# A change to a kernel

A Trainium2 kernel in raw Bass. Each change is traced through the code before it is run; then its result is given, and at the end why.

## The inputs

From the reference program:

~~~python
kernel_name = 'mk_adj_resnorm_d1_adj_r2_ec7791'
_drawn_inputs = setup_inputs
def setup_inputs(seed: int=0):
    np.random.seed(seed)
    _w = jnp.asarray
    def _rec_inputs():
        import jax
        import jax.numpy as jnp
        _gk = jax.random.key(seed)
        x = -9.806e-05 + 1 * jax.random.normal(jax.random.fold_in(_gk, 1), (4096, 64), jnp.float32)
        _a = jax.random.bernoulli(jax.random.fold_in(_gk, 2), 0.000488281, (4096, 4096))
        adj = _a.astype(jnp.int32)
        return (x, adj)
    x, adj = _rec_inputs()
    def _L0_gnn_setup():
        import jax, jax.numpy as jnp
        import numpy as np
        ALPHA = 0.2
        NEG_BIG = -9000000000000000.0
        key = jax.random.key(seed)
        k1, k2, k3, k4, k5 = jax.random.split(key, 5)
        N, M, F_in, F_out = (4096, 4096, 64, 64)
        item_embs = jax.random.normal(k1, (N, F_in), dtype=jnp.float32)
        entity_embs = jax.random.normal(k2, (M, F_in), dtype=jnp.float32)
        adj = jax.random.randint(k3, (N, M), 0, 2, dtype=jnp.int32)
        W = jax.random.normal(k4, (F_in, F_out), dtype=jnp.float32)
        a = jax.random.normal(k5, (2 * F_out, 1), dtype=jnp.float32)
        return {'item_embs': item_embs, 'entity_embs': entity_embs, 'adj': adj, 'W': W, 'a': a}
    _L0_gnn_all = _L0_gnn_setup()
    _L0_gnn_in = {k: v for k, v in _L0_gnn_all.items() if k in ('entity_embs', 'W', 'a')}
    del _L0_gnn_all
    return {'x': x, 'adj': adj, 'L0_gnn_entity_embs': _L0_gnn_in['entity_embs'], 'L0_gnn_W': _L0_gnn_in['W'], 'L0_gnn_a': _L0_gnn_in['a']}
def setup_inputs(seed=0):
    import zlib
    import numpy as np
    out = dict(_drawn_inputs(seed))
    spreads = {}
    factors = {}
    for name, (base, spread) in spreads.items():
        noise = np.random.default_rng([zlib.crc32(name.encode()), seed]).standard_normal(out[name].shape)
        drawn = base * np.exp(spread * noise) if base else spread * noise
        out[name] = jnp.asarray(drawn.astype(out[name].dtype))
    for name, factor in factors.items():
        out[name] = (out[name] * factor).astype(out[name].dtype)
    return out
~~~

## The kernel

This version passes the check below.

~~~python
from contextlib import ExitStack
import concourse.bass as bass
from concourse import mybir
ALU = mybir.AluOpType
ACT = mybir.ActivationFunctionType
BF16 = mybir.dt.bfloat16
F32 = mybir.dt.float32
I32 = mybir.dt.int32
U16 = mybir.dt.uint16
AX_X = mybir.AxisListType.X
RMAX = bass.bass_isa.ReduceOp.max
P = 128
ALPHA = 0.2
EPS = 1e-5
WALL = 2.0 ** 90
LEVELS = 65000.0
WIDTHS = (512, 1024, 1024, 1024, 512)
def gat_layernorm(nc: bass.Bass, adj_t, x_t, x_rows, ent_t, ent_rows, w_t, a_cols, out):
    F, NJ = ent_t.shape
    NI = x_t.shape[1]
    WIDTH = WIDTHS
    BLOCKS, IB = len(WIDTH), max(WIDTH)
    START = [sum(WIDTH[:b]) for b in range(BLOCKS)]
    TILES = NJ // P
    PAIRS = TILES // 2
    CH = IB // P
    C_ALL = NI // P
    FE = F + 2
    BANK = 512
    BC = 4
    LAG = 3
    RING = PAIRS + LAG + 3
    AHEAD = 2
    PEEL = LAG + 7
    PR = 4
    with ExitStack() as ctx:
        def sb(name, shape, dt):
            return ctx.enter_context(nc.sbuf_tensor(name, shape, dt))
        def sem(name):
            return ctx.enter_context(nc.semaphore(name))
        aux = ctx.enter_context(nc.psum_tensor("aux", [P, 4 * BANK], F32))
        numer = [ctx.enter_context(nc.psum_tensor(f"numer{i}", [P, IB], F32)) for i in range(2)]
        adj_in = sb("adj_in", [P, 2, 2 * IB], I32)
        walls = sb("walls", [P, RING * 2 * IB], BF16)
        level = sb("level", [P, 2, IB], U16)
        top = sb("top", [P, 2, IB], U16)
        topf = sb("topf", [P, IB], F32)
        diag_a = topf[:, :].rearrange("p (c j) -> p c j", j=P)
        diag_b = sb("diag_b", [P, CH, P], F32)
        row_a = sb("row_a", [P, 2, IB], F32)
        row_b = sb("row_b", [P, 2, IB], F32)
        z = sb("z", [P, 4, IB], F32)
        masked = sb("masked", [P, 2, IB], F32)
        prob = sb("prob", [P, PR, IB], F32)
        ZR = 4
        ent = sb("ent", [P, TILES * FE], F32)
        ent3 = ent[:, :].rearrange("p (t f) -> p t f", f=FE)
        xr = sb("xr", [P, C_ALL, F], F32)
        numer_sb = sb("numer_sb", [P, IB], F32)
        ident = sb("ident", [P, P], F32)
        ones = sb("ones", [P, P], F32)
        wt = sb("wt", [F, F], F32)
        ac = sb("ac", [F, 2], F32)
        wa = sb("wa", [F, 2], F32)
        s2 = sb("s2", [P, TILES], F32)
        s2_08 = sb("s2_08", [P, TILES], F32)
        s2_02 = sb("s2_02", [P, TILES], F32)
        s2_lev = sb("s2_lev", [P, TILES], F32)
        s1 = sb("s1", [P, C_ALL], F32)
        ext = sb("ext", [P, 2], F32)
        gext = sb("gext", [P, 2], F32)
        sc = sb("sc", [P, 4], F32)
        q = sb("q", [P, CH], F32)
        mu = sb("mu", [P, CH], F32)
        sm = sb("sm", [P, CH], F32)
        mx = sb("mx", [P, CH], F32)
        col_a = sb("col_a", [P, CH], F32)
        col_b = sb("col_b", [P, CH], F32)
        bare = sb("bare", [P, C_ALL], F32)
        ent_sum = sb("ent_sum", [P, FE], F32)
        uniform = sb("uniform", [P, CH, FE], F32)
        rden = sb("rden", [P, CH], F32)
        h = sb("h", [P, CH, F], F32)
        neg = sb("neg", [P, CH, F], F32)
        eneg = neg
        y = sb("y", [P, CH, F], F32)
        sq = neg
        mean = sb("mean", [P, CH], F32)
        var = sb("var", [P, CH], F32)
        rstd = sb("rstd", [P, CH], F32)
        wall_col = sb("wall_col", [P, 1], F32)
        half = sb("half", [P, CH], F32)
        yout = neg
        tview = walls[:, (RING - 8) * 2 * IB:RING * 2 * IB].bitcast(F32)
        entT = tview[0:F, 0:NJ]
        xT = tview[0:F, NJ:NJ + NI]
        adj_loaded = [sem(f"adj_loaded{i}") for i in range(2)]
        w_loaded = sem("w_loaded")
        entT_loaded = sem("entT_loaded")
        xT_loaded = sem("xT_loaded")
        ent_loaded = sem("ent_loaded")
        x_loaded = sem("x_loaded")
        out_stored = sem("out_stored")
        ones_made = sem("ones_made")
        ident_zero = sem("ident_zero")
        ident_made = sem("ident_made")
        pad_made = sem("pad_made")
        wall_made = sem("wall_made")
        half_made = sem("half_made")
        wa_mm = sem("wa_mm")
        wa_made = sem("wa_made")
        s2_mm = sem("s2_mm")
        s1_mm = sem("s1_mm")
        sum_mm = sem("sum_mm")
        setup = sem("setup")
        ext_made = sem("ext_made")
        gext_made = sem("gext_made")
        sum_made = sem("sum_made")
        walls_made = sem("walls_made")
        level_made = sem("level_made")
        top_made = sem("top_made")
        z_made = sem("z_made")
        masked_made = sem("masked_made")
        prob_made = sem("prob_made")
        prob_used = sem("prob_used")
        topf_made = sem("topf_made")
        topT_made = sem("topT_made")
        col = sem("col")
        diag_made = sem("diag_made")
        rows_mm = sem("rows_mm")
        rows_made = sem("rows_made")
        numer_copied = sem("numer_copied")
        numerT_made = sem("numerT_made")
        uniform_made = sem("uniform_made")
        fin = sem("fin")
        eneg_made = sem("eneg_made")
        sq_made = sem("sq_made")
        rstd_made = sem("rstd_made")
        COLS = 7
        FINS = 13
        NEG_AT, Y_AT, VAR_AT = 5, 10, 12
        def slot(b, v, t=0, n=2):
            s = ((PAIRS * b + v) % RING) * (2 * IB)
            return walls[:, bass.ds(s + t * WIDTH[b], n * WIDTH[b])]
        def steps(eng, do):
            for k in range(BLOCKS + 2):
                for u in range(PEEL):
                    do(k, u)
                if k <= BLOCKS:
                    with eng.Fori(PEEL // 2, PAIRS // 2) as w:
                        do(k, w * 2)
                        do(k, w * 2 + 1, 1)
        def second(k, u, lag=LAG):
            early = isinstance(u, int) and u < lag
            b, v = (k - 2, u + PAIRS - lag) if early else (k - 1, u - lag)
            return (b, v) if 0 <= b < BLOCKS else None
        block = ctx.enter_context(nc.Block())
        @block.sync
        def _(sp):
            sp.dma_start(wt[:, :], w_t).then_inc(w_loaded, 16)
            sp.dma_start(ac[:, :], a_cols).then_inc(w_loaded, 16)
            sp.dma_start(entT, ent_t).then_inc(entT_loaded, 16)
            def load(k, u, odd):
                if not (k == 0 and isinstance(u, int) and u < 2):
                    sp.wait_ge(walls_made, PAIRS * k + u - 1)
                w = WIDTH[k]
                src = adj_t[NJ * START[k]:NJ * (START[k] + w)].rearrange("(v p m) -> v p m", p=P, m=2 * w)
                src = src[bass.ds(u, 1)].rearrange("v p m -> (v p) m")
                sp.dma_start(adj_in[:, odd, 0:2 * w], src).then_inc(adj_loaded[odd], 16)
            load(0, 0, 0)
            sp.dma_start(xT, x_t).then_inc(xT_loaded, 16)
            load(0, 1, 1)
            sp.dma_start(ent3[:, :, 0:F], ent_rows).then_inc(ent_loaded, 16)
            sp.dma_start(xr[:, :, :], x_rows).then_inc(x_loaded, 16)
            for k in range(BLOCKS + 2):
                if k < BLOCKS:
                    with sp.Fori(1 if k == 0 else 0, 3 * PAIRS // 8) as w:
                        load(k, w * 2, 0)
                        load(k, w * 2 + 1, 1)
                if k >= 2:
                    b = k - 2
                    sp.wait_ge(fin, FINS * (b + 1))
                    here = slice(START[b] // P, (START[b] + WIDTH[b]) // P)
                    sp.dma_start(out[:, here, :], yout[:, 0:WIDTH[b] // P, :]).then_inc(out_stored, 16)
                if k < BLOCKS:
                    with sp.Fori(3 * PAIRS // 8, PAIRS // 2) as w:
                        load(k, w * 2, 0)
                        load(k, w * 2 + 1, 1)
            sp.wait_ge(out_stored, 16 * BLOCKS)
        @block.scalar
        def _(act):
            def step(k, u, odd=None):
                odd = u % 2 if odd is None and isinstance(u, int) else (odd or 0)
                g = PAIRS * k + u
                if k < BLOCKS:
                    act.wait_ge(adj_loaded[odd], 16 * (PAIRS // 2 * k + 1) + 8 * (u - odd))
                    if k >= 2 or (k == 1 and not (isinstance(u, int) and u < RING - PAIRS)):
                        act.wait_ge(masked_made, 2 * (g - RING + 1))
                    nc.scalar.activation(slot(k, u), adj_in[:, odd, 0:2 * WIDTH[k]], ACT.Relu,
                                         bias=wall_col[:, :], scale=-WALL).then_inc(walls_made, 1)
                if second(k, u, LAG + AHEAD):
                    b, v = second(k, u, LAG + AHEAD)
                    place = 2 * ((odd + LAG + AHEAD) % 2)
                    for t in range(2):
                        n = TILES * b + 2 * v + t
                        act.wait_ge(masked_made, n + 1)
                        if not (b == 0 and isinstance(v, int) and v < PR // 2):
                            act.wait_ge(prob_used, n + 1 - PR)
                        nc.scalar.activation(prob[:, place + t, 0:WIDTH[b]], masked[:, t, 0:WIDTH[b]], ACT.Exp,
                                             bias=s2_02[:, bass.ds(2 * v + t, 1)]).then_inc(prob_made, 1)
                if 1 <= k <= BLOCKS and isinstance(u, int) and u == AHEAD + 1:
                    w = WIDTH[k - 1]
                    act.wait_ge(rows_mm, k)
                    nc.scalar.copy(row_a[:, (k - 1) % 2, 0:w], aux[:, 0:w]).then_inc(rows_made, 1)
                    nc.scalar.copy(row_b[:, (k - 1) % 2, 0:w], aux[:, IB:IB + w]).then_inc(rows_made, 1)
                if k >= 2 and isinstance(u, int):
                    b = k - 2
                    w, ch = WIDTH[b], WIDTH[b] // P
                    if u == LAG + AHEAD:
                        act.wait_ge(prob_used, TILES * (b + 1))
                        if b >= 1:
                            act.wait_ge(numerT_made, b)
                        nc.scalar.copy(numer_sb[0:FE, 0:w], numer[b % 2][0:FE, 0:w]).then_inc(numer_copied, 1)
                    if u == LAG + AHEAD + 2:
                        act.wait_ge(fin, FINS * b + NEG_AT)
                        nc.scalar.activation(eneg[:, 0:ch, :], neg[:, 0:ch, :], ACT.Exp).then_inc(eneg_made, 1)
                    if u == LAG + AHEAD + 3:
                        act.wait_ge(fin, FINS * b + Y_AT)
                        nc.scalar.activation(sq[:, 0:ch, :], y[:, 0:ch, :], ACT.Square).then_inc(sq_made, 1)
                if k == 0 and isinstance(u, int) and u == PEEL - 1:
                    act.wait_ge(s1_mm, 1)
            act.wait_ge(wall_made, 1)
            steps(act, step)
        @block.gpsimd
        def _(pool):
            nc.gpsimd.memset(ident[:, :], 0.0).then_inc(ident_zero, 1)
            pool.wait_ge(ident_zero, 1)
            nc.gpsimd.affine_select(out=ident[:, :], in_=ident[:, :], compare_op=ALU.not_equal, fill=1.0, base=0,
                                    pattern=[[-1, P]], channel_multiplier=1).then_inc(ident_made, 1)
            nc.gpsimd.memset(ent3[:, :, F:FE], 1.0).then_inc(pad_made, 1)
            nc.gpsimd.memset(half[:, :], -0.5).then_inc(half_made, 1)
            pool.wait_ge(ext_made, 2)
            nc.gpsimd.partition_all_reduce(gext[:, :], ext[:, :], P, RMAX).then_inc(gext_made, 1)
            def step(k, u, odd=None):
                odd = u % 2 if odd is None and isinstance(u, int) else (odd or 0)
                if k >= 2 and isinstance(u, int) and u == LAG:
                    b = k - 2
                    pool.wait_ge(sum_made, 1)
                    pool.wait_ge(col, COLS * (b + 1))
                    ch, c0 = WIDTH[b] // P, START[b] // P
                    nc.gpsimd.tensor_tensor(uniform[:, 0:ch, :],
                                            bare[:, c0:c0 + ch].unsqueeze(2).to_broadcast([P, ch, FE]),
                                            ent_sum[:, :].unsqueeze(1).to_broadcast([P, ch, FE]),
                                            ALU.mult).then_inc(uniform_made, 1)
                if second(k, u):
                    b, v = second(k, u)
                    for t in range(2):
                        n = TILES * b + 2 * v + t
                        pool.wait_ge(z_made, n + 1)
                        if not (b == 0 and isinstance(v, int) and v == 0):
                            pool.wait_ge(prob_made, n - 1)
                        nc.gpsimd.tensor_tensor(masked[:, t, 0:WIDTH[b]], z[:, 2 * ((odd + LAG) % 2) + t, 0:WIDTH[b]],
                                                slot(b, v, t, 1),
                                                ALU.subtract).then_inc(masked_made, 1)
                if k >= 2 and isinstance(u, int) and u == LAG + 4:
                    b = k - 2
                    pool.wait_ge(fin, FINS * b + VAR_AT)
                    ch = WIDTH[b] // P
                    nc.gpsimd.tensor_tensor(rstd[:, 0:ch], var[:, 0:ch], half[:, 0:ch], ALU.pow).then_inc(rstd_made, 1)
            steps(pool, step)
        @block.vector
        def _(dve):
            n_setup = [0]
            def link(ins):
                n_setup[0] += 1
                ins.then_inc(setup, 1)
                dve.wait_ge(setup, n_setup[0])
            nc.vector.memset(wall_col[:, :], WALL).then_inc(wall_made, 1)
            nc.vector.memset(ones[:, :], 1.0).then_inc(ones_made, 1)
            dve.wait_ge(wa_mm, 1)
            nc.vector.tensor_copy(wa[:, :], aux[0:F, BANK:BANK + 2]).then_inc(wa_made, 1)
            dve.wait_ge(s2_mm, 1)
            link(nc.vector.tensor_copy(s2[:, :], aux[:, 0:TILES]))
            nc.vector.tensor_reduce(ext[:, 0:1], s2[:, :], AX_X, ALU.max).then_inc(ext_made, 1)
            link(nc.vector.tensor_scalar(s2_lev[:, :], s2[:, :], -1.0, None, ALU.mult))
            nc.vector.tensor_reduce(ext[:, 1:2], s2_lev[:, :], AX_X, ALU.max).then_inc(ext_made, 1)
            nc.vector.tensor_scalar(s2_08[:, :], s2[:, :], 1.0 - ALPHA, None, ALU.mult)
            link(nc.vector.tensor_scalar(s2_02[:, :], s2[:, :], ALPHA, None, ALU.mult))
            dve.wait_ge(gext_made, 1)
            link(nc.vector.tensor_tensor(sc[:, 0:1], gext[:, 0:1], gext[:, 1:2], ALU.add))
            link(nc.vector.tensor_scalar(sc[:, 1:2], sc[:, 0:1], 1e-6, 1.0 / LEVELS, ALU.max, ALU.mult))
            link(nc.vector.reciprocal(sc[:, 2:3], sc[:, 1:2]))
            link(nc.vector.tensor_scalar(s2_lev[:, :], s2[:, :], gext[:, 1:2], sc[:, 2:3], ALU.add, ALU.mult))
            link(nc.vector.tensor_scalar(s2_lev[:, :], s2_lev[:, :], 1.0, None, ALU.add))
            def top_ends(b):
                dve.wait_ge(top_made, (PAIRS - 1) * (b + 1))
                if b >= 1:
                    dve.wait_ge(rows_mm, b)
                w = WIDTH[b]
                nc.vector.tensor_tensor(topf[:, 0:w], top[:, 0, 0:w], top[:, 1, 0:w], ALU.max).then_inc(topf_made, 1)
            def columns(b):
                n = [COLS * b]
                def chain(ins):
                    n[0] += 1
                    ins.then_inc(col, 1)
                    dve.wait_ge(col, n[0])
                ch, c0 = WIDTH[b] // P, START[b] // P
                here = slice(c0, c0 + ch)
                dve.wait_ge(topT_made, b + 1)
                chain(nc.vector.tensor_reduce(q[:, 0:ch], aux[:, 0:WIDTH[b]].rearrange("p (c j) -> p c j", j=P), AX_X, ALU.max))
                chain(nc.vector.tensor_scalar(bare[:, here], q[:, 0:ch], 0.0, None, ALU.is_equal))
                chain(nc.vector.tensor_scalar(mu[:, 0:ch], q[:, 0:ch], sc[:, 1:2], gext[:, 1:2], ALU.mult, ALU.subtract))
                chain(nc.vector.tensor_tensor(sm[:, 0:ch], mu[:, 0:ch], s1[:, here], ALU.add))
                chain(nc.vector.scalar_tensor_tensor(out=mx[:, 0:ch], in0=sm[:, 0:ch], scalar=ALPHA, in1=sm[:, 0:ch],
                                                     op0=ALU.mult, op1=ALU.max))
                chain(nc.vector.tensor_tensor(col_a[:, 0:ch], s1[:, here], mx[:, 0:ch], ALU.subtract))
                chain(nc.vector.scalar_tensor_tensor(out=col_b[:, 0:ch], in0=s1[:, here], scalar=ALPHA, in1=mx[:, 0:ch],
                                                     op0=ALU.mult, op1=ALU.subtract))
                if b == 0:
                    dve.wait_ge(ident_made, 1)
                for d, c in ((diag_a, col_a), (diag_b, col_b)):
                    nc.vector.tensor_tensor(d[:, 0:ch, :], ident[:, :].unsqueeze(1).to_broadcast([P, ch, P]),
                                            c[:, 0:ch].unsqueeze(2).to_broadcast([P, ch, P]),
                                            ALU.mult).then_inc(diag_made, 1)
            def finish(b, part):
                n = [FINS * b + {0: 0, 1: NEG_AT, 2: Y_AT, 3: VAR_AT}[part]]
                def chain(ins, hold=True):
                    n[0] += 1
                    ins.then_inc(fin, 1)
                    if hold:
                        dve.wait_ge(fin, n[0])
                ch, c0 = WIDTH[b] // P, START[b] // P
                wide = [P, ch, F]
                xs = xr[:, c0:c0 + ch, :]
                if part == 0:
                    dve.wait_ge(numerT_made, b + 1)
                    dve.wait_ge(uniform_made, b + 1)
                    banks, per = ch // BC, BC * FE
                    tr = aux[:, 0:banks * BANK].rearrange("p (a r) -> p a r", r=BANK)[:, :, 0:per]
                    uni = uniform[:, 0:ch, :].rearrange("p (a c) f -> p a (c f)", a=banks)
                    chain(nc.vector.tensor_tensor(uni, tr, uni, ALU.add))
                    chain(nc.vector.reciprocal(rden[:, 0:ch].unsqueeze(2), uniform[:, 0:ch, F:F + 1]))
                    chain(nc.vector.tensor_tensor(h[:, 0:ch, :], uniform[:, 0:ch, 0:F], rden[:, 0:ch].unsqueeze(2).to_broadcast(wide),
                                                  ALU.mult))
                    if b == 0:
                        dve.wait_ge(x_loaded, 16)
                    chain(nc.vector.tensor_tensor(h[:, 0:ch, :], h[:, 0:ch, :], xs, ALU.add))
                    if b >= 1:
                        dve.wait_ge(out_stored, 16 * b)
                    chain(nc.vector.tensor_scalar(neg[:, 0:ch, :], h[:, 0:ch, :], 0.0, None, ALU.min), hold=False)
                if part == 1:
                    dve.wait_ge(eneg_made, b + 1)
                    chain(nc.vector.scalar_tensor_tensor(out=h[:, 0:ch, :], in0=h[:, 0:ch, :], scalar=0.0, in1=eneg[:, 0:ch, :],
                                                         op0=ALU.max, op1=ALU.add))
                    chain(nc.vector.scalar_tensor_tensor(out=h[:, 0:ch, :], in0=h[:, 0:ch, :], scalar=-1.0, in1=xs,
                                                         op0=ALU.add, op1=ALU.add))
                    chain(nc.vector.tensor_reduce(mean[:, 0:ch], h[:, 0:ch, :], AX_X, ALU.add))
                    chain(nc.vector.tensor_scalar(mean[:, 0:ch], mean[:, 0:ch], 1.0 / F, None, ALU.mult))
                    chain(nc.vector.tensor_tensor(y[:, 0:ch, :], h[:, 0:ch, :], mean[:, 0:ch].unsqueeze(2).to_broadcast(wide),
                                                  ALU.subtract), hold=False)
                if part == 2:
                    dve.wait_ge(sq_made, b + 1)
                    chain(nc.vector.tensor_reduce(var[:, 0:ch], sq[:, 0:ch, :], AX_X, ALU.add))
                    chain(nc.vector.tensor_scalar(var[:, 0:ch], var[:, 0:ch], 1.0 / F, EPS, ALU.mult, ALU.add), hold=False)
                if part == 3:
                    dve.wait_ge(rstd_made, b + 1)
                    chain(nc.vector.tensor_tensor(yout[:, 0:ch, :], y[:, 0:ch, :],
                                                  rstd[:, 0:ch].unsqueeze(2).to_broadcast(wide), ALU.mult), hold=False)
            def step(k, u, odd=None):
                g = PAIRS * k + u
                fixed = isinstance(u, int)
                odd = u % 2 if odd is None and fixed else (odd or 0)
                if 1 <= k <= BLOCKS and fixed and u == 0:
                    top_ends(k - 1)
                if k < BLOCKS:
                    dve.wait_ge(walls_made, g + 1)
                    first = fixed and u == 0
                    dst = top if first else level
                    if first and k >= 1:
                        dve.wait_ge(topf_made, k)
                    if not first and not (k == 0 and fixed and u == 1):
                        dve.wait_ge(top_made, (PAIRS - 1) * k + u - 1)
                    for t in range(2):
                        nc.vector.tensor_scalar(dst[:, t, 0:WIDTH[k]], slot(k, u, t, 1), 0.0, s2_lev[:, bass.ds(2 * u + t, 1)],
                                                ALU.is_equal, ALU.mult).then_inc(level_made, 1)
                sec = second(k, u)
                for t in range(2):
                    if sec:
                        b, v = sec
                        n = TILES * b + 2 * v + t
                        if fixed and v == 0 and t == 0:
                            dve.wait_ge(rows_made, 2 * (b + 1))
                        if not (b == 0 and fixed and v < ZR // 2):
                            dve.wait_ge(masked_made, n + 1 - ZR)
                        nc.vector.scalar_tensor_tensor(out=z[:, 2 * ((odd + LAG) % 2) + t, 0:WIDTH[b]],
                                                       in0=row_a[:, b % 2, 0:WIDTH[b]],
                                                       scalar=s2_08[:, bass.ds(2 * v + t, 1)], in1=row_b[:, b % 2, 0:WIDTH[b]],
                                                       op0=ALU.add, op1=ALU.max).then_inc(z_made, 1)
                    if t == 0 and k < BLOCKS and not first:
                        dve.wait_ge(level_made, 2 * (g + 1))
                        now = top[:, :, 0:WIDTH[k]]
                        nc.vector.tensor_tensor(now, now, level[:, :, 0:WIDTH[k]],
                                                ALU.max).then_inc(top_made, 1)
                if 1 <= k <= BLOCKS and fixed and u == 1:
                    columns(k - 1)
                if k >= 2 and fixed and LAG + 1 <= u <= LAG + 4:
                    finish(k - 2, u - LAG - 1)
                if k == 0 and fixed and u == PEEL - 1:
                    dve.wait_ge(s1_mm, 1)
                    link(nc.vector.tensor_copy(s1[:, :], aux[:, 3 * BANK:3 * BANK + C_ALL]))
                    dve.wait_ge(sum_mm, 1)
                    nc.vector.tensor_copy(ent_sum[:, :], aux[:, 2 * BANK:2 * BANK + FE]).then_inc(sum_made, 1)
            steps(dve, step)
        @block.tensor
        def _(pe):
            pe.wait_ge(w_loaded, 32)
            nc.tensor.matmul(aux[0:F, BANK:BANK + 2], wt[:, :], ac[:, :], start=True, stop=True).then_inc(wa_mm, 1)
            pe.wait_ge(wa_made, 1)
            pe.wait_ge(entT_loaded, 16)
            for t in range(TILES):
                mm = nc.tensor.matmul(aux[:, t:t + 1], entT[:, t * P:(t + 1) * P], wa[:, 1:2], start=True, stop=True)
            mm.then_inc(s2_mm, 1)
            pe.wait_ge(xT_loaded, 16)
            for t in range(C_ALL):
                mm = nc.tensor.matmul(aux[:, 3 * BANK + t:3 * BANK + t + 1], xT[:, t * P:(t + 1) * P], wa[:, 0:1],
                                      start=True, stop=True)
            mm.then_inc(s1_mm, 1)
            pe.wait_ge(ent_loaded, 16)
            pe.wait_ge(pad_made, 1)
            pe.wait_ge(ones_made, 1)
            for t in range(TILES):
                mm = nc.tensor.matmul(aux[:, 2 * BANK:2 * BANK + FE], ones[:, :], ent3[:, t, :],
                                      start=(t == 0), stop=(t == TILES - 1))
            mm.then_inc(sum_mm, 1)
            pe.wait_ge(ident_made, 1)
            def step(k, u, odd=None):
                fixed = isinstance(u, int)
                odd = u % 2 if odd is None and fixed else (odd or 0)
                if 1 <= k <= BLOCKS and fixed and u == 0:
                    b = k - 1
                    pe.wait_ge(topf_made, b + 1)
                    if b == 0:
                        pe.wait_ge(sum_made, 1)
                    if b >= 2:
                        pe.wait_ge(fin, FINS * (b - 2) + 1)
                    for c in range(WIDTH[b] // P):
                        mm = nc.tensor.transpose(aux[:, c * P:(c + 1) * P], topf[:, c * P:(c + 1) * P], ident[:, :])
                    mm.then_inc(topT_made, 1)
                if k >= 2 and fixed and u == LAG + 1:
                    b = k - 2
                    pe.wait_ge(numer_copied, b + 1)
                    if k <= BLOCKS:
                        pe.wait_ge(rows_made, 2 * k)
                    if b >= 1:
                        pe.wait_ge(fin, FINS * (b - 1) + 1)
                    for c in range(WIDTH[b] // P):
                        at = c // BC * BANK + c % BC * FE
                        mm = nc.tensor.transpose(aux[:, at:at + FE], numer_sb[0:FE, c * P:(c + 1) * P],
                                                 ident[0:FE, 0:FE])
                    mm.then_inc(numerT_made, 1)
                if second(k, u):
                    b, v = second(k, u)
                    first = fixed and v == 0
                    last = fixed and v == PAIRS - 1
                    for t in range(2):
                        pe.wait_ge(prob_made, TILES * b + 2 * v + t + 1)
                        if first and t == 0 and b >= 2:
                            pe.wait_ge(numer_copied, b - 1)
                        for i in range(WIDTH[b] // BANK):
                            mm = nc.tensor.matmul(numer[b % 2][0:FE, i * BANK:(i + 1) * BANK],
                                                  ent[:, bass.ds((2 * v + t) * FE, FE)],
                                                  prob[:, 2 * ((odd + LAG) % 2) + t, i * BANK:(i + 1) * BANK],
                                                  start=first and t == 0, stop=last and t == 1)
                        mm.then_inc(prob_used, 1)
                if 1 <= k <= BLOCKS and fixed and u == 1:
                    b = k - 1
                    pe.wait_ge(diag_made, 2 * (b + 1))
                    for r, d in enumerate((diag_a, diag_b)):
                        dflat = d[:, :, :].rearrange("p c j -> p (c j)")
                        for i in range(WIDTH[b] // BANK):
                            mm = nc.tensor.matmul(aux[:, r * IB + i * BANK:r * IB + (i + 1) * BANK], ones[:, :],
                                                  dflat[:, i * BANK:(i + 1) * BANK], start=True, stop=True)
                    mm.then_inc(rows_mm, 1)
            for k in range(BLOCKS + 2):
                for u in range(PAIRS if k <= BLOCKS else PEEL):
                    step(k, u)
def kernel(x, adj, L0_gnn_entity_embs, L0_gnn_W, L0_gnn_a):
    import numpy as np
    import concourse.bacc as bacc
    from concourse.bass_utils import run_bass_kernel_spmd
    x, adj, ent, w, a = (np.asarray(v) for v in (x, adj, L0_gnn_entity_embs, L0_gnn_W, L0_gnn_a))
    n_i, n_j = adj.shape
    f = w.shape[1]
    pairs = n_j // 256
    cut = [sum(WIDTHS[:b]) for b in range(len(WIDTHS) + 1)]
    assert cut[-1] == n_i
    arrays = {
        "adj_t": np.concatenate([adj[lo:hi].reshape(hi - lo, pairs, 2, 128).transpose(1, 3, 2, 0).reshape(-1)
                                 for lo, hi in zip(cut, cut[1:])]),
        "x_t": x.T,
        "x_rows": x.reshape(n_i // 128, 128, f).transpose(1, 0, 2),
        "ent_t": ent.T,
        "ent_rows": ent.reshape(n_j // 128, 128, f).transpose(1, 0, 2),
        "w_t": w.T,
        "a_cols": a.reshape(2, f).T,
    }
    arrays = {k: np.ascontiguousarray(v) for k, v in arrays.items()}
    nc = bacc.Bacc("TRN2", target_bir_lowering=False, num_devices=1)
    args = {k: nc.dram_tensor(k, v.shape, mybir.dt.from_np(v.dtype), kind="ExternalInput").ap()
            for k, v in arrays.items()}
    out = nc.dram_tensor("out", (128, n_i // 128, f), F32, kind="ExternalOutput").ap()
    gat_layernorm(nc, out=out, **args)
    r = run_bass_kernel_spmd(nc, [arrays], core_ids=[0])
    return r.results[0]["out"].transpose(1, 0, 2).reshape(n_i, f)
~~~

## The check

Each version is built for the chip and then run in the instruction-level simulator with its race detector on. The run must end, and the outputs must be finite and agree with the reference within bounds. A version can fail by a data race, a semaphore race, a deadlock, NaN or inf, wrong values, a read of memory that it has not written, or a refusal by the build. The simulator fills memory that was never written with NaN and refuses most reads of bytes that still belong to an earlier tile.

## Change 1, to the kernel above

~~~diff
--- before.py
+++ after.py
@@ -16,8 +16,7 @@
 LEVELS = 65000.0
 WIDTHS = (512, 1024, 1024, 1024, 512)
 def gat_layernorm(nc: bass.Bass, adj_t, x_t, x_rows, ent_t, ent_rows, w_t, a_cols, out):
-    F, NJ = ent_t.shape
-    NI = x_t.shape[1]
+    NJ, NI, F = 2 * ent_t.shape[1], 2 * x_t.shape[1], w_t.shape[0]
     WIDTH = WIDTHS
     BLOCKS, IB = len(WIDTH), max(WIDTH)
     START = [sum(WIDTH[:b]) for b in range(BLOCKS)]
@@ -28,10 +27,10 @@
     FE = F + 2
     BANK = 512
     BC = 4
-    LAG = 3
+    LAG = 4
     RING = PAIRS + LAG + 3
     AHEAD = 2
-    PEEL = LAG + 7
+    PEEL = LAG + 8
     PR = 4
     with ExitStack() as ctx:
         def sb(name, shape, dt):
@@ -56,12 +55,12 @@
         ent = sb("ent", [P, TILES * FE], F32)
         ent3 = ent[:, :].rearrange("p (t f) -> p t f", f=FE)
         xr = sb("xr", [P, C_ALL, F], F32)
-        numer_sb = sb("numer_sb", [P, IB], F32)
+        numer_sb = diag_b[:, :, :].rearrange("p c j -> p (c j)")
         ident = sb("ident", [P, P], F32)
         ones = sb("ones", [P, P], F32)
         wt = sb("wt", [F, F], F32)
         ac = sb("ac", [F, 2], F32)
-        wa = sb("wa", [F, 2], F32)
+        wa = sb("wa", [P, 2], F32)
         s2 = sb("s2", [P, TILES], F32)
         s2_08 = sb("s2_08", [P, TILES], F32)
         s2_02 = sb("s2_02", [P, TILES], F32)
@@ -91,14 +90,15 @@
         wall_col = sb("wall_col", [P, 1], F32)
         half = sb("half", [P, CH], F32)
         yout = neg
-        tview = walls[:, (RING - 8) * 2 * IB:RING * 2 * IB].bitcast(F32)
-        entT = tview[0:F, 0:NJ]
-        xT = tview[0:F, NJ:NJ + NI]
+        tview = walls[:, (RING - 4) * 2 * IB:RING * 2 * IB].bitcast(F32)
+        entT = tview[:, 0:NJ // 2]
+        xT = tview[:, NJ // 2:(NJ + NI) // 2]
         adj_loaded = [sem(f"adj_loaded{i}") for i in range(2)]
         w_loaded = sem("w_loaded")
         entT_loaded = sem("entT_loaded")
         xT_loaded = sem("xT_loaded")
         ent_loaded = sem("ent_loaded")
+        ent_made = sem("ent_made")
         x_loaded = sem("x_loaded")
         out_stored = sem("out_stored")
         ones_made = sem("ones_made")
@@ -142,6 +142,10 @@
         def slot(b, v, t=0, n=2):
             s = ((PAIRS * b + v) % RING) * (2 * IB)
             return walls[:, bass.ds(s + t * WIDTH[b], n * WIDTH[b])]
+        def score_cols(bank):
+            return aux[:, bank * BANK:(bank + 2) * BANK].rearrange("p (h t) -> p h t", h=2)[:, :, 0:TILES // 2]
+        def score_col(bank, t):
+            return score_cols(bank)[:, t // (TILES // 2), t % (TILES // 2):t % (TILES // 2) + 1]
         def steps(eng, do):
             for k in range(BLOCKS + 2):
                 for u in range(PEEL):
@@ -159,7 +163,7 @@
         def _(sp):
             sp.dma_start(wt[:, :], w_t).then_inc(w_loaded, 16)
             sp.dma_start(ac[:, :], a_cols).then_inc(w_loaded, 16)
-            sp.dma_start(entT, ent_t).then_inc(entT_loaded, 16)
+            sp.dma_start(entT[:, :], ent_t).then_inc(entT_loaded, 16)
             def load(k, u, odd):
                 if not (k == 0 and isinstance(u, int) and u < 2):
                     sp.wait_ge(walls_made, PAIRS * k + u - 1)
@@ -168,15 +172,19 @@
                 src = src[bass.ds(u, 1)].rearrange("v p m -> (v p) m")
                 sp.dma_start(adj_in[:, odd, 0:2 * w], src).then_inc(adj_loaded[odd], 16)
             load(0, 0, 0)
-            sp.dma_start(xT, x_t).then_inc(xT_loaded, 16)
             load(0, 1, 1)
-            sp.dma_start(ent3[:, :, 0:F], ent_rows).then_inc(ent_loaded, 16)
-            sp.dma_start(xr[:, :, :], x_rows).then_inc(x_loaded, 16)
+            sp.dma_start(xT[:, :], x_t).then_inc(xT_loaded, 16)
+            load(0, 2, 0)
+            load(0, 3, 1)
+            sp.dma_start(xr[:, 0:TILES, :], ent_rows).then_inc(ent_loaded, 16)
             for k in range(BLOCKS + 2):
                 if k < BLOCKS:
-                    with sp.Fori(1 if k == 0 else 0, 3 * PAIRS // 8) as w:
+                    with sp.Fori(2 if k == 0 else 0, 3 * PAIRS // 8) as w:
                         load(k, w * 2, 0)
                         load(k, w * 2 + 1, 1)
+                if k == 1:
+                    sp.wait_ge(ent_made, 1)
+                    sp.dma_start(xr[:, :, :], x_rows).then_inc(x_loaded, 16)
                 if k >= 2:
                     b = k - 2
                     sp.wait_ge(fin, FINS * (b + 1))
@@ -192,6 +200,25 @@
             def step(k, u, odd=None):
                 odd = u % 2 if odd is None and isinstance(u, int) else (odd or 0)
                 g = PAIRS * k + u
+                if 1 <= k <= BLOCKS and isinstance(u, int) and u == AHEAD + 3:
+                    w = WIDTH[k - 1]
+                    act.wait_ge(rows_mm, k)
+                    nc.scalar.copy(row_a[:, (k - 1) % 2, 0:w], aux[:, 0:w]).then_inc(rows_made, 1)
+                    nc.scalar.copy(row_b[:, (k - 1) % 2, 0:w], aux[:, IB:IB + w]).then_inc(rows_made, 1)
+                if k >= 2 and isinstance(u, int):
+                    b = k - 2
+                    w, ch = WIDTH[b], WIDTH[b] // P
+                    if u == LAG + AHEAD + 2:
+                        act.wait_ge(prob_used, TILES * (b + 1))
+                        if b >= 1:
+                            act.wait_ge(numerT_made, b)
+                        nc.scalar.copy(numer_sb[0:FE, 0:w], numer[b % 2][0:FE, 0:w]).then_inc(numer_copied, 1)
+                    if u == LAG + AHEAD + 3:
+                        act.wait_ge(fin, FINS * b + NEG_AT)
+                        nc.scalar.activation(eneg[:, 0:ch, :], neg[:, 0:ch, :], ACT.Exp).then_inc(eneg_made, 1)
+                    if u == LAG + AHEAD + 4:
+                        act.wait_ge(fin, FINS * b + Y_AT)
+                        nc.scalar.activation(sq[:, 0:ch, :], y[:, 0:ch, :], ACT.Square).then_inc(sq_made, 1)
                 if k < BLOCKS:
                     act.wait_ge(adj_loaded[odd], 16 * (PAIRS // 2 * k + 1) + 8 * (u - odd))
                     if k >= 2 or (k == 1 and not (isinstance(u, int) and u < RING - PAIRS)):
@@ -208,25 +235,6 @@
                             act.wait_ge(prob_used, n + 1 - PR)
                         nc.scalar.activation(prob[:, place + t, 0:WIDTH[b]], masked[:, t, 0:WIDTH[b]], ACT.Exp,
                                              bias=s2_02[:, bass.ds(2 * v + t, 1)]).then_inc(prob_made, 1)
-                if 1 <= k <= BLOCKS and isinstance(u, int) and u == AHEAD + 1:
-                    w = WIDTH[k - 1]
-                    act.wait_ge(rows_mm, k)
-                    nc.scalar.copy(row_a[:, (k - 1) % 2, 0:w], aux[:, 0:w]).then_inc(rows_made, 1)
-                    nc.scalar.copy(row_b[:, (k - 1) % 2, 0:w], aux[:, IB:IB + w]).then_inc(rows_made, 1)
-                if k >= 2 and isinstance(u, int):
-                    b = k - 2
-                    w, ch = WIDTH[b], WIDTH[b] // P
-                    if u == LAG + AHEAD:
-                        act.wait_ge(prob_used, TILES * (b + 1))
-                        if b >= 1:
-                            act.wait_ge(numerT_made, b)
-                        nc.scalar.copy(numer_sb[0:FE, 0:w], numer[b % 2][0:FE, 0:w]).then_inc(numer_copied, 1)
-                    if u == LAG + AHEAD + 2:
-                        act.wait_ge(fin, FINS * b + NEG_AT)
-                        nc.scalar.activation(eneg[:, 0:ch, :], neg[:, 0:ch, :], ACT.Exp).then_inc(eneg_made, 1)
-                    if u == LAG + AHEAD + 3:
-                        act.wait_ge(fin, FINS * b + Y_AT)
-                        nc.scalar.activation(sq[:, 0:ch, :], y[:, 0:ch, :], ACT.Square).then_inc(sq_made, 1)
                 if k == 0 and isinstance(u, int) and u == PEEL - 1:
                     act.wait_ge(s1_mm, 1)
             act.wait_ge(wall_made, 1)
@@ -241,6 +249,8 @@
             nc.gpsimd.memset(half[:, :], -0.5).then_inc(half_made, 1)
             pool.wait_ge(ext_made, 2)
             nc.gpsimd.partition_all_reduce(gext[:, :], ext[:, :], P, RMAX).then_inc(gext_made, 1)
+            pool.wait_ge(ent_loaded, 16)
+            nc.gpsimd.tensor_copy(ent3[:, :, 0:F], xr[:, 0:TILES, :]).then_inc(ent_made, 1)
             def step(k, u, odd=None):
                 odd = u % 2 if odd is None and isinstance(u, int) else (odd or 0)
                 if k >= 2 and isinstance(u, int) and u == LAG:
@@ -252,6 +262,11 @@
                                             bare[:, c0:c0 + ch].unsqueeze(2).to_broadcast([P, ch, FE]),
                                             ent_sum[:, :].unsqueeze(1).to_broadcast([P, ch, FE]),
                                             ALU.mult).then_inc(uniform_made, 1)
+                if k >= 2 and isinstance(u, int) and u == LAG + 5:
+                    b = k - 2
+                    pool.wait_ge(fin, FINS * b + VAR_AT)
+                    ch = WIDTH[b] // P
+                    nc.gpsimd.tensor_tensor(rstd[:, 0:ch], var[:, 0:ch], half[:, 0:ch], ALU.pow).then_inc(rstd_made, 1)
                 if second(k, u):
                     b, v = second(k, u)
                     for t in range(2):
@@ -262,11 +277,6 @@
                         nc.gpsimd.tensor_tensor(masked[:, t, 0:WIDTH[b]], z[:, 2 * ((odd + LAG) % 2) + t, 0:WIDTH[b]],
                                                 slot(b, v, t, 1),
                                                 ALU.subtract).then_inc(masked_made, 1)
-                if k >= 2 and isinstance(u, int) and u == LAG + 4:
-                    b = k - 2
-                    pool.wait_ge(fin, FINS * b + VAR_AT)
-                    ch = WIDTH[b] // P
-                    nc.gpsimd.tensor_tensor(rstd[:, 0:ch], var[:, 0:ch], half[:, 0:ch], ALU.pow).then_inc(rstd_made, 1)
             steps(pool, step)
         @block.vector
         def _(dve):
@@ -278,9 +288,9 @@
             nc.vector.memset(wall_col[:, :], WALL).then_inc(wall_made, 1)
             nc.vector.memset(ones[:, :], 1.0).then_inc(ones_made, 1)
             dve.wait_ge(wa_mm, 1)
-            nc.vector.tensor_copy(wa[:, :], aux[0:F, BANK:BANK + 2]).then_inc(wa_made, 1)
+            nc.vector.tensor_copy(wa[:, :], aux[:, BANK:BANK + 2]).then_inc(wa_made, 1)
             dve.wait_ge(s2_mm, 1)
-            link(nc.vector.tensor_copy(s2[:, :], aux[:, 0:TILES]))
+            link(nc.vector.tensor_copy(s2[:, :].rearrange("p (h t) -> p h t", h=2), score_cols(0)))
             nc.vector.tensor_reduce(ext[:, 0:1], s2[:, :], AX_X, ALU.max).then_inc(ext_made, 1)
             link(nc.vector.tensor_scalar(s2_lev[:, :], s2[:, :], -1.0, None, ALU.mult))
             nc.vector.tensor_reduce(ext[:, 1:2], s2_lev[:, :], AX_X, ALU.max).then_inc(ext_made, 1)
@@ -403,33 +413,37 @@
                                                 ALU.max).then_inc(top_made, 1)
                 if 1 <= k <= BLOCKS and fixed and u == 1:
                     columns(k - 1)
-                if k >= 2 and fixed and LAG + 1 <= u <= LAG + 4:
-                    finish(k - 2, u - LAG - 1)
+                if k >= 2 and fixed and LAG + 2 <= u <= LAG + 5:
+                    finish(k - 2, u - LAG - 2)
                 if k == 0 and fixed and u == PEEL - 1:
                     dve.wait_ge(s1_mm, 1)
-                    link(nc.vector.tensor_copy(s1[:, :], aux[:, 3 * BANK:3 * BANK + C_ALL]))
+                    link(nc.vector.tensor_copy(s1[:, :].rearrange("p (h t) -> p h t", h=2), score_cols(2)))
                     dve.wait_ge(sum_mm, 1)
-                    nc.vector.tensor_copy(ent_sum[:, :], aux[:, 2 * BANK:2 * BANK + FE]).then_inc(sum_made, 1)
+                    nc.vector.tensor_copy(ent_sum[:, :], numer[1][:, 0:FE]).then_inc(sum_made, 1)
             steps(dve, step)
         @block.tensor
         def _(pe):
             pe.wait_ge(w_loaded, 32)
-            nc.tensor.matmul(aux[0:F, BANK:BANK + 2], wt[:, :], ac[:, :], start=True, stop=True).then_inc(wa_mm, 1)
+            nc.tensor.matmul(aux[0:F, BANK:BANK + 2], wt[:, :], ac[:, :], start=True, stop=True)
+            nc.tensor.matmul(aux[F:P, BANK:BANK + 2], wt[:, :], ac[:, :], start=True, stop=True).then_inc(wa_mm, 1)
             pe.wait_ge(wa_made, 1)
             pe.wait_ge(entT_loaded, 16)
-            for t in range(TILES):
-                mm = nc.tensor.matmul(aux[:, t:t + 1], entT[:, t * P:(t + 1) * P], wa[:, 1:2], start=True, stop=True)
+            for t in (t + h * TILES // 2 for t in range(TILES // 2) for h in range(2)):
+                lo, at = F * (t // (TILES // 2)), t % (TILES // 2) * P
+                mm = nc.tensor.matmul(score_col(0, t), entT[lo:lo + F, at:at + P], wa[lo:lo + F, 1:2],
+                                      start=True, stop=True)
             mm.then_inc(s2_mm, 1)
             pe.wait_ge(xT_loaded, 16)
-            for t in range(C_ALL):
-                mm = nc.tensor.matmul(aux[:, 3 * BANK + t:3 * BANK + t + 1], xT[:, t * P:(t + 1) * P], wa[:, 0:1],
+            for t in (t + h * C_ALL // 2 for t in range(C_ALL // 2) for h in range(2)):
+                lo, at = F * (t // (C_ALL // 2)), t % (C_ALL // 2) * P
+                mm = nc.tensor.matmul(score_col(2, t), xT[lo:lo + F, at:at + P], wa[lo:lo + F, 0:1],
                                       start=True, stop=True)
             mm.then_inc(s1_mm, 1)
-            pe.wait_ge(ent_loaded, 16)
+            pe.wait_ge(ent_made, 1)
             pe.wait_ge(pad_made, 1)
             pe.wait_ge(ones_made, 1)
             for t in range(TILES):
-                mm = nc.tensor.matmul(aux[:, 2 * BANK:2 * BANK + FE], ones[:, :], ent3[:, t, :],
+                mm = nc.tensor.matmul(numer[1][:, 0:FE], ones[:, :], ent3[:, t, :],
                                       start=(t == 0), stop=(t == TILES - 1))
             mm.then_inc(sum_mm, 1)
             pe.wait_ge(ident_made, 1)
@@ -446,6 +460,15 @@
                     for c in range(WIDTH[b] // P):
                         mm = nc.tensor.transpose(aux[:, c * P:(c + 1) * P], topf[:, c * P:(c + 1) * P], ident[:, :])
                     mm.then_inc(topT_made, 1)
+                if 1 <= k <= BLOCKS and fixed and u == 1:
+                    b = k - 1
+                    pe.wait_ge(diag_made, 2 * (b + 1))
+                    for r, d in enumerate((diag_a, diag_b)):
+                        dflat = d[:, :, :].rearrange("p c j -> p (c j)")
+                        for i in range(WIDTH[b] // BANK):
+                            mm = nc.tensor.matmul(aux[:, r * IB + i * BANK:r * IB + (i + 1) * BANK], ones[:, :],
+                                                  dflat[:, i * BANK:(i + 1) * BANK], start=True, stop=True)
+                    mm.then_inc(rows_mm, 1)
                 if k >= 2 and fixed and u == LAG + 1:
                     b = k - 2
                     pe.wait_ge(numer_copied, b + 1)
@@ -472,15 +495,6 @@
                                                   prob[:, 2 * ((odd + LAG) % 2) + t, i * BANK:(i + 1) * BANK],
                                                   start=first and t == 0, stop=last and t == 1)
                         mm.then_inc(prob_used, 1)
-                if 1 <= k <= BLOCKS and fixed and u == 1:
-                    b = k - 1
-                    pe.wait_ge(diag_made, 2 * (b + 1))
-                    for r, d in enumerate((diag_a, diag_b)):
-                        dflat = d[:, :, :].rearrange("p c j -> p (c j)")
-                        for i in range(WIDTH[b] // BANK):
-                            mm = nc.tensor.matmul(aux[:, r * IB + i * BANK:r * IB + (i + 1) * BANK], ones[:, :],
-                                                  dflat[:, i * BANK:(i + 1) * BANK], start=True, stop=True)
-                    mm.then_inc(rows_mm, 1)
             for k in range(BLOCKS + 2):
                 for u in range(PAIRS if k <= BLOCKS else PEEL):
                     step(k, u)
@@ -497,9 +511,9 @@
     arrays = {
         "adj_t": np.concatenate([adj[lo:hi].reshape(hi - lo, pairs, 2, 128).transpose(1, 3, 2, 0).reshape(-1)
                                  for lo, hi in zip(cut, cut[1:])]),
-        "x_t": x.T,
+        "x_t": x.reshape(2, n_i // 2, f).transpose(0, 2, 1).reshape(2 * f, n_i // 2),
         "x_rows": x.reshape(n_i // 128, 128, f).transpose(1, 0, 2),
-        "ent_t": ent.T,
+        "ent_t": ent.reshape(2, n_j // 2, f).transpose(0, 2, 1).reshape(2 * f, n_j // 2),
         "ent_rows": ent.reshape(n_j // 128, 128, f).transpose(1, 0, 2),
         "w_t": w.T,
         "a_cols": a.reshape(2, f).T,
~~~

### Trace

1. The diff, hunk by hunk.
- Shapes: `NJ`, `NI` = 4096 and `F` = 64, now taken from the folded inputs.
- `LAG` 3→4, so `RING` = 23; `PEEL` 10→12.
- `numer_sb` becomes a view of `diag_b`.
- `wa` becomes [128, 2].
- `tview` becomes the last 4 ring slots; `entT` and `xT` are [128, 2048].
- New semaphore `ent_made`; new helpers `score_cols` and `score_col`.
- SP: loads are reordered; `ent_rows` is staged in `xr`; `x_rows` is loaded at k == 1 after `ent_made`.
- ACT: the fixed blocks move to the top of `step`. The row copies go to u = 5, the numer copy to u = 8, `eneg` to u = 9, `sq` to u = 10.
- POOL: a new copy `xr`→`ent3`; `rstd` moves to u = 9, ahead of `masked`.
- DVE: PSUM reads follow the new layout; `finish` runs at u = 6..9.
- PE: two `wa` matmuls; half-height score matmuls; the sum goes to `numer[1]`; the row matmuls move up inside u = 1.
- Host: `x_t` and `ent_t` are folded to 128 rows.

2. Space. `walls` grows by one slot of 4096 B and `numer_sb` drops 4096 B, so SBUF per partition is unchanged. PSUM stays at 4 + 2 + 2 banks.

3. Setup operands. `aux[F:P, BANK:BANK + 2]` starts at partition 64, a legal column tile. Score matmuls take `entT[lo:lo + F]` and `wa[lo:lo + F]` from the same start, 0 or 64. The Trainium skill, "PSUM — Partial Sum Buffer", states that different row tiles must not write one bank at once. `score_col(0, t)` puts h = 0 in bank 0 and h = 1 in bank 1; `score_col(2, t)` uses banks 2 and 3. Each row tile therefore has its own bank. The s2 write to bank 1 columns 0..15 covers the `wa` result, and `pe.wait_ge(wa_made, 1)` comes first.

4. Staging. `xr` is written by the DMA (`ent_loaded`), read by POOL after `pool.wait_ge(ent_loaded, 16)`, and reloaded only after `sp.wait_ge(ent_made, 1)`. PE waits on `ent_made` and `pad_made` before the sum. `tview` occupies slots 19..22, first overwritten by ACT at k = 1, u = 3, after `act.wait_ge(s1_mm, 1)` at k = 0, u = 11. `numer[1]` is read into `ent_sum`, then `sum_made` is waited for by PE at k = 1, u = 0, before block 1 accumulates there.

5. Step numbering. `steps` peels u = 0..11 and loops w = 6..7 for u = 12..15, which covers all 16 pairs. `second(k, u)` with lag 4 gives, at k = 2: u = 0..3 → b = 0, v = 12..15; u ≥ 4 → b = 1, v = u − 4. ACT uses lag 6: u = 0..5 → b = 0, v = 10..15; u = 6 → (1, 0); u = 7 → (1, 1).

6. Rows at k = 1. ACT u = 5 waits `rows_mm` ≥ 1, which PE gives at u = 1 after `diag_made` ≥ 2 from DVE u = 1. DVE u = 4 waits `rows_made` ≥ 2, so ACT must reach the top of u = 5. Before that, ACT writes walls u = 0..4 with no `masked_made` wait (u < 7), and `second(1, u, 6)` is None for u < 6. ACT gets there, so k = 1 runs through. At k = 2, ACT u = 4 needs `masked_made` ≥ 30 (v = 14), from POOL u = 2, and its wall wait is 2·(36 − 22) = 28. Both come from steps before DVE u = 4, so `rows_made` reaches 4.

7. The numer copy against PE at k = 2. In the passing version PE transposes at u = LAG + 1 = 4 and ACT copies at the end of u = LAG + AHEAD = 5, after one exp pair of the next block. Now PE transposes at u = 5 with `pe.wait_ge(numer_copied, b + 1)`, and ACT copies at the top of u = 8. Can ACT reach u = 8 while PE is held at u = 5?
- PE before u = 5: all of b = 0 (`prob_used` = 32) and, at u = 4, pair (1, 0), n = 32, 33, which needs `prob_made` ≥ 34 from ACT u = 6. `prob_used` then stands at 34.
- ACT u = 6: n = 32, 33 wait `prob_used` ≥ 29, 30, which are met.
- ACT u = 7: n = 34, 35 wait `prob_used` ≥ 31, 32, also met. They also wait `masked_made` ≥ 35, 36, from POOL u = 5, which waits `z_made` ≥ 35, 36 from DVE u = 5.
- DVE u = 5 needs `walls_made` ≥ 38 (ACT u = 5) and `masked_made` ≥ 31, 32. `finish` starts only at the end of u = 6, so DVE u = 5 is free. POOL u = 5 waits `prob_made` ≥ 33, 34, given by ACT u = 6.
- The wall at ACT u = 7 needs `masked_made` ≥ 2·(39 − 22) = 34, from POOL u = 4.
ACT reaches u = 8, `prob_used` ≥ 32 holds, and the copy runs.

8. The finish chain at k = 2. DVE end of u = 6 runs part 0 after `numerT_made` ≥ 1, now available, and gives `fin` = 5. ACT u = 8 exps n = 36, 37: `masked_made` ≥ 38 from POOL u = 6, with z from DVE u = 6, issued before part 0. ACT u = 9 waits `fin` ≥ 5 and makes `eneg`. DVE u = 7 makes z 38, 39, then part 1. ACT u = 9 exps n = 38, 39 from those. ACT u = 10 waits `fin` ≥ 10 and makes `sq`; DVE end of u = 8 runs part 2, `fin` = 12. POOL top of u = 9 makes `rstd`; DVE end of u = 9 runs part 3. DVE u = 9 first makes z for n = 42, 43, waiting `masked_made` ≥ 39, 40 from POOL u = 7. No cycle arises. At k = 6, `second` is None from u = 4 (u = 6 on ACT), leaving only this chain.

9. The alias `numer_sb` = `diag_b`, four pairs.
- ACT copy (k, u = 8) after PE's read of `diag_b` (k, u = 1): ACT waited `rows_mm` ≥ k at u = 5. At k = 6 it waited `rows_mm` ≥ 5 a round earlier. DVE's diag write precedes through `diag_made`.
- PE transpose after the copy: `numer_copied`.
- DVE rewrites `diag_b` at (k + 1, u = 1) after PE's transposes: DVE waited `numerT_made` ≥ b + 1 at (k, u = 6).
- That rewrite after PE's earlier row matmuls: `top_ends` waits `rows_mm` ≥ b.
All four are ordered. The transposes read `numer_sb[0:FE]` over columns the copy just wrote.

10. `aux` and rings. Transposes at u = 5 wait `rows_made` ≥ 2k for k ≤ `BLOCKS`. The `topf` transposes at the next u = 0 wait `fin` ≥ 13(b − 2) + 1 with b = k − 1, the part-0 read of the previous round. The row matmuls at k = 1 into banks 0 and 2 follow `sum_made`, which follows the `s1` copy through `link`. The `prob` place 2·((odd + 6) % 2) matches PE's 2·((odd + 4) % 2), both equal to v's parity. Wall reuse waits `masked_made` ≥ 2(g − 22), both tiles of pair g − 23; POOL lags 20 pairs, within the ring. ACT's copy of `numer[b % 2]` and PE's writes to the other tensor use different banks.

11. SP. At k = 1 the `x_rows` load waits `ent_made`, set in setup. `load(0, 2, 0)` waits `walls_made` ≥ 1, independent of `ent_loaded`. The store at k ≥ 2 follows loads u = 0..11 where k < `BLOCKS`, and waits `fin` ≥ 13(b + 1), made at DVE u = 9.

12. Weighing. No cycle and no unordered pair was found. The riskiest new access is ACT's copy into `numer_sb` over `diag_b`, closed by `act.wait_ge(rows_mm, k)` and `dve.wait_ge(numerT_made, b + 1)`. The tightest wait is ACT u = 7 at `prob_used` ≥ 32, met before PE blocks. The forecast is a pass.

Verdict before the run: it passes the check (chance of passing: 77 in 100).

### Result

The version passed the check.

## Why change 1 passed

A near version failed with a data race:

~~~text
PsumBankConflict: PSUM bank conflict (core 0): PE WRITE(aux) and the earlier PE WRITE(aux) both use PSUM bank 0, partitions 0-31, and nothing orders them: the earlier instruction is PE instruction #18 and engine PE is only synchronized with PE instructions through #2. PSUM collision: two Tensor Engine matmuls from different row tiles (stationary operands at SBUF partitions 0 and 64, tiling mode 64x128) write the same PSUM bank quadrant (partitions 0-127 and 0-127) without ordering. The PE array runs different row tiles of one tiling mode concurrently; on trn2 this is NRT error 1004 (PSUM_COLLISION) at 4 or more fp32 columns per matmul and silently wrong sums at 1-2 columns.
[cut]
~~~

From that version to this one:

~~~diff
--- before.py
+++ after.py
@@ -143,4 +143,8 @@
             s = ((PAIRS * b + v) % RING) * (2 * IB)
             return walls[:, bass.ds(s + t * WIDTH[b], n * WIDTH[b])]
+        def score_cols(bank):
+            return aux[:, bank * BANK:(bank + 2) * BANK].rearrange("p (h t) -> p h t", h=2)[:, :, 0:TILES // 2]
+        def score_col(bank, t):
+            return score_cols(bank)[:, t // (TILES // 2), t % (TILES // 2):t % (TILES // 2) + 1]
         def steps(eng, do):
             for k in range(BLOCKS + 2):
@@ -287,5 +291,5 @@
             nc.vector.tensor_copy(wa[:, :], aux[:, BANK:BANK + 2]).then_inc(wa_made, 1)
             dve.wait_ge(s2_mm, 1)
-            link(nc.vector.tensor_copy(s2[:, :], aux[:, 0:TILES]))
+            link(nc.vector.tensor_copy(s2[:, :].rearrange("p (h t) -> p h t", h=2), score_cols(0)))
             nc.vector.tensor_reduce(ext[:, 0:1], s2[:, :], AX_X, ALU.max).then_inc(ext_made, 1)
             link(nc.vector.tensor_scalar(s2_lev[:, :], s2[:, :], -1.0, None, ALU.mult))
@@ -414,7 +418,7 @@
                 if k == 0 and fixed and u == PEEL - 1:
                     dve.wait_ge(s1_mm, 1)
-                    link(nc.vector.tensor_copy(s1[:, :], aux[:, 3 * BANK:3 * BANK + C_ALL]))
+                    link(nc.vector.tensor_copy(s1[:, :].rearrange("p (h t) -> p h t", h=2), score_cols(2)))
                     dve.wait_ge(sum_mm, 1)
-                    nc.vector.tensor_copy(ent_sum[:, :], aux[:, 2 * BANK:2 * BANK + FE]).then_inc(sum_made, 1)
+                    nc.vector.tensor_copy(ent_sum[:, :], numer[1][:, 0:FE]).then_inc(sum_made, 1)
             steps(dve, step)
         @block.tensor
@@ -425,13 +429,13 @@
             pe.wait_ge(wa_made, 1)
             pe.wait_ge(entT_loaded, 16)
-            for t in range(TILES):
+            for t in (t + h * TILES // 2 for t in range(TILES // 2) for h in range(2)):
                 lo, at = F * (t // (TILES // 2)), t % (TILES // 2) * P
-                mm = nc.tensor.matmul(aux[:, t:t + 1], entT[lo:lo + F, at:at + P], wa[lo:lo + F, 1:2],
+                mm = nc.tensor.matmul(score_col(0, t), entT[lo:lo + F, at:at + P], wa[lo:lo + F, 1:2],
                                       start=True, stop=True)
             mm.then_inc(s2_mm, 1)
             pe.wait_ge(xT_loaded, 16)
-            for t in range(C_ALL):
+            for t in (t + h * C_ALL // 2 for t in range(C_ALL // 2) for h in range(2)):
                 lo, at = F * (t // (C_ALL // 2)), t % (C_ALL // 2) * P
-                mm = nc.tensor.matmul(aux[:, 3 * BANK + t:3 * BANK + t + 1], xT[lo:lo + F, at:at + P], wa[lo:lo + F, 0:1],
+                mm = nc.tensor.matmul(score_col(2, t), xT[lo:lo + F, at:at + P], wa[lo:lo + F, 0:1],
                                       start=True, stop=True)
             mm.then_inc(s1_mm, 1)
@@ -440,5 +444,5 @@
             pe.wait_ge(ones_made, 1)
             for t in range(TILES):
-                mm = nc.tensor.matmul(aux[:, 2 * BANK:2 * BANK + FE], ones[:, :], ent3[:, t, :],
+                mm = nc.tensor.matmul(numer[1][:, 0:FE], ones[:, :], ent3[:, t, :],
                                       start=(t == 0), stop=(t == TILES - 1))
             mm.then_inc(sum_mm, 1)
~~~

Folding `ent_t` and `x_t` to 128 rows makes the score matmuls read `entT[lo:lo + F]` and `xT[lo:lo + F]` from partition 0 or 64, which are two row tiles. The deciding rule comes from the Trainium skill, "PSUM — Partial Sum Buffer": different row tiles must not write one bank at once. The message agrees with it.

The near version kept `aux[:, t:t + 1]`, so all 32 columns lay in bank 0. Two `wa` matmuls come first, so PE instruction #18 is likely t = 15 (`lo` = 0) and the later write t = 16 (`lo` = 64). PE was synchronized only through #2, likely by `pe.wait_ge(wa_made, 1)`. Before the fold the same destination was safe because every stationary operand started at partition 0.

Here `score_col(0, t)` sends t < 16 to bank 0 and the rest to bank 1, and `score_col(2, t)` uses banks 2 and 3. The interleaved neighbours never share a bank. Bank 1 also held the `wa` result, and `pe.wait_ge(wa_made, 1)` orders that reuse. Bank 2 now holds scores, so the sum moves to `numer[1][:, 0:FE]`, which is read before `sum_made`.

For one-column matmuls the page and the message give silently wrong sums on a chip; that was not run.

The trace in hindsight. Step 3 decided it: it cited the row-tile rule and placed each half in its own bank. No step that bears on the result proves false. Two slips are harmless: step 1 says that `F` comes from the folded inputs, but it is `w_t.shape[0]`, which is not folded, and the `prob` places in step 10 are twice v's parity. Step 12 ranked the `numer_sb` alias over `diag_b` as the riskiest access, while the near run points at the score banks. Step 9 listed four pairs and left out the copy against the previous block's transposes, which `act.wait_ge(numerT_made, b)` closes. The result settles, for the build and the simulator only, the column tile at `aux[F:P, BANK:BANK + 2]` and the absence of a cycle in steps 6 to 8. No step rested on left-out lines or a guess.

To carry over. When a change folds an operand so that matmuls take stationary data from different start partitions, list the PSUM bank each row tile writes. Check that no bank quadrant is shared by different row tiles of one tiling mode without a wait or an explicit drain, and that the earlier users of the newly taken banks are moved or ordered.
